# LayerNorm statistics: aggregation moved from VectorE to GpSimd, with the normalise chain rewritten

A Trainium2 kernel in raw Bass, reviewed for correctness before it was run.

## The reference

~~~python
import numpy as np
import jax
import jax.numpy as jnp
def _softmax(x, axis=-1):
    return jax.nn.softmax(x, axis=axis)
def _gelu(x):
    return jax.nn.gelu(x, approximate=True)
def _silu(x):
    return jax.nn.silu(x)
def _sigmoid(x):
    return jax.nn.sigmoid(x)
def _layernorm(x, axis=-1, eps=1e-05):
    m = jnp.mean(x, axis=axis, keepdims=True)
    v = jnp.var(x, axis=axis, keepdims=True)
    return (x - m) / jnp.sqrt(v + eps)
def _scatter_add(tgt, idx, src, axis=0):
    return tgt.at[idx].add(src)
def _segment_sum(src, seg, n):
    return jax.ops.segment_sum(src, seg, n)
kernel_name = 'mk_conv_seq_d2_conv_nhwc256_r2_46553b'
def setup_inputs(seed: int=0):
    np.random.seed(seed)
    _w = jnp.asarray
    def _rec_inputs():
        import jax
        import jax.numpy as jnp
        _gk = jax.random.key(seed)
        x = -0.0002091 + 1 * jax.random.normal(jax.random.fold_in(_gk, 1), (32, 56, 56, 128), jnp.float32)
        return x
    x = _rec_inputs()
    def _L0_conv_setup():
        import jax, jax.numpy as jnp
        import numpy as np
        from jax import lax
        EPS = 0.001
        CARDINALITY = 32
        DN = ('NHWC', 'HWIO', 'NHWC')
        def _bn(x, gamma, beta, mean, var):
            return (x - mean) * lax.rsqrt(var + EPS) * gamma + beta
        key = jax.random.key(seed)
        ks = jax.random.split(key, 8)
        B, H, W = (32, 56, 56)
        F = 32
        mid = 2 * F
        cout = 4 * F
        x = jax.random.normal(ks[0], (B, H, W, cout), jnp.float32)
        w1 = jax.random.normal(ks[1], (1, 1, cout, mid), jnp.float32) * 0.05
        w2 = jax.random.normal(ks[2], (3, 3, mid // CARDINALITY, mid), jnp.float32) * 0.05
        w3 = jax.random.normal(ks[3], (1, 1, mid, cout), jnp.float32) * 0.05
        def bn_params(k, c):
            k1, k2, k3, k4 = jax.random.split(k, 4)
            gamma = 1.0 + 0.1 * jax.random.normal(k1, (c,), jnp.float32)
            beta = 0.1 * jax.random.normal(k2, (c,), jnp.float32)
            mean = 0.1 * jax.random.normal(k3, (c,), jnp.float32)
            var = jax.random.uniform(k4, (c,), jnp.float32) + 0.5
            return (gamma, beta, mean, var)
        g1, b1, m1, v1 = bn_params(ks[4], mid)
        g2, b2, m2, v2 = bn_params(ks[5], mid)
        g3, b3, m3, v3 = bn_params(ks[6], cout)
        return dict(x=x, w1=w1, g1=g1, b1=b1, m1=m1, v1=v1, w2=w2, g2=g2, b2=b2, m2=m2, v2=v2, w3=w3, g3=g3, b3=b3, m3=m3, v3=v3)
    _L0_conv_all = _L0_conv_setup()
    _L0_conv_in = {k: v for k, v in _L0_conv_all.items() if k in ('w1', 'g1', 'b1', 'm1', 'v1', 'w2', 'g2', 'b2', 'm2', 'v2', 'w3', 'g3', 'b3', 'm3', 'v3')}
    del _L0_conv_all
    def _L1_conv_setup():
        import jax, jax.numpy as jnp
        import numpy as np
        WS = (7, 7)
        SS = (3, 3)
        NUM_HEADS = 8
        NEG = -1000000000.0
        def _rel_index(ws):
            Wh, Ww = ws
            ch, cw = np.meshgrid(np.arange(Wh), np.arange(Ww), indexing='ij')
            coords = np.stack([ch, cw]).reshape(2, -1)
            rel = coords[:, :, None] - coords[:, None, :]
            rel = rel.transpose(1, 2, 0).astype(np.int64)
            rel[..., 0] += Wh - 1
            rel[..., 1] += Ww - 1
            rel[..., 0] *= 2 * Ww - 1
            return rel.sum(-1)
        def _swin_mask(H, W, ws, ss):
            img = np.zeros((H, W))
            hs = (slice(0, -ws[0]), slice(-ws[0], -ss[0]), slice(-ss[0], None)) if 0 < ss[0] < ws[0] else (slice(None),)
            wsl = (slice(0, -ws[1]), slice(-ws[1], -ss[1]), slice(-ss[1], None)) if 0 < ss[1] < ws[1] else (slice(None),)
            cnt = 0
            for h in hs:
                for w in wsl:
                    img[h, w] = cnt
                    cnt += 1
            m = img.reshape(H // ws[0], ws[0], W // ws[1], ws[1]).transpose(0, 2, 1, 3).reshape(-1, ws[0] * ws[1])
            diff = m[:, None, :] - m[:, :, None]
            return np.where(diff != 0, NEG, 0.0).astype(np.float32)
        def _coords_table(ws, h_times, ws_scalar, ws_scalar2, pow_para):
            Wh, Ww = ws
            ch = jnp.arange(-(Wh - 1), Wh, dtype=jnp.float32) / max(Wh - 1, 1)
            cw = jnp.arange(-(Ww - 1), Ww, dtype=jnp.float32) / max(Ww - 1, 1)
            tab = jnp.stack(jnp.meshgrid(ch, cw, indexing='ij'), axis=-1)
            tab = tab * h_times
            tab = jnp.sign(tab) * jnp.power(jnp.abs(tab) * ws_scalar + 1e-06, pow_para) / ws_scalar2
            return tab.reshape(-1, 2)
        def _ln(x, w, b):
            mu = x.mean(-1, keepdims=True)
            var = x.var(-1, keepdims=True)
            return (x - mu) / jnp.sqrt(var + 1e-05) * w + b
        key = jax.random.key(seed)
        ks = jax.random.split(key, 8)
        B, H, W, C = (32, 56, 56, 128)
        hid = 4 * C
        s = 0.02
        return {'x': jax.random.normal(ks[0], (B, H, W, C), jnp.float32), 'norm1_w': jnp.ones((C,), jnp.float32), 'norm1_b': jnp.zeros((C,), jnp.float32), 'qkv_w': jax.random.normal(ks[1], (3 * C, C), jnp.float32) * s, 'proj_w': jax.random.normal(ks[2], (C, C), jnp.float32) * s, 'proj_b': jnp.zeros((C,), jnp.float32), 'cpb_w1': jax.random.normal(ks[3], (256, 2), jnp.float32) * s, 'cpb_b1': jnp.zeros((256,), jnp.float32), 'cpb_w2': jax.random.normal(ks[4], (NUM_HEADS, 256), jnp.float32) * s, 'h_times': jnp.asarray(2.0, jnp.float32), 'pow_para': jnp.asarray(0.0, jnp.float32), 'ws_scalar': jnp.asarray(1.0, jnp.float32), 'ws_scalar2': jnp.asarray(2.0, jnp.float32), 'norm2_w': jnp.ones((C,), jnp.float32), 'norm2_b': jnp.zeros((C,), jnp.float32), 'fc1_w': jax.random.normal(ks[5], (hid, C), jnp.float32) * s, 'fc1_b': jnp.zeros((hid,), jnp.float32), 'fc2_w': jax.random.normal(ks[6], (C, hid), jnp.float32) * s, 'fc2_b': jnp.zeros((C,), jnp.float32)}
    _L1_conv_all = _L1_conv_setup()
    _L1_conv_in = {k: v for k, v in _L1_conv_all.items() if k in ('norm1_w', 'norm1_b', 'qkv_w', 'proj_w', 'proj_b', 'cpb_w1', 'cpb_b1', 'cpb_w2', 'h_times', 'pow_para', 'ws_scalar', 'ws_scalar2', 'norm2_w', 'norm2_b', 'fc1_w', 'fc1_b', 'fc2_w', 'fc2_b')}
    del _L1_conv_all
    return {'x': x, 'L0_conv_w1': _L0_conv_in['w1'], 'L0_conv_g1': _L0_conv_in['g1'], 'L0_conv_b1': _L0_conv_in['b1'], 'L0_conv_m1': _L0_conv_in['m1'], 'L0_conv_v1': _L0_conv_in['v1'], 'L0_conv_w2': _L0_conv_in['w2'], 'L0_conv_g2': _L0_conv_in['g2'], 'L0_conv_b2': _L0_conv_in['b2'], 'L0_conv_m2': _L0_conv_in['m2'], 'L0_conv_v2': _L0_conv_in['v2'], 'L0_conv_w3': _L0_conv_in['w3'], 'L0_conv_g3': _L0_conv_in['g3'], 'L0_conv_b3': _L0_conv_in['b3'], 'L0_conv_m3': _L0_conv_in['m3'], 'L0_conv_v3': _L0_conv_in['v3'], 'L1_conv_norm1_w': _L1_conv_in['norm1_w'], 'L1_conv_norm1_b': _L1_conv_in['norm1_b'], 'L1_conv_qkv_w': _L1_conv_in['qkv_w'], 'L1_conv_proj_w': _L1_conv_in['proj_w'], 'L1_conv_proj_b': _L1_conv_in['proj_b'], 'L1_conv_cpb_w1': _L1_conv_in['cpb_w1'], 'L1_conv_cpb_b1': _L1_conv_in['cpb_b1'], 'L1_conv_cpb_w2': _L1_conv_in['cpb_w2'], 'L1_conv_h_times': _L1_conv_in['h_times'], 'L1_conv_pow_para': _L1_conv_in['pow_para'], 'L1_conv_ws_scalar': _L1_conv_in['ws_scalar'], 'L1_conv_ws_scalar2': _L1_conv_in['ws_scalar2'], 'L1_conv_norm2_w': _L1_conv_in['norm2_w'], 'L1_conv_norm2_b': _L1_conv_in['norm2_b'], 'L1_conv_fc1_w': _L1_conv_in['fc1_w'], 'L1_conv_fc1_b': _L1_conv_in['fc1_b'], 'L1_conv_fc2_w': _L1_conv_in['fc2_w'], 'L1_conv_fc2_b': _L1_conv_in['fc2_b']}
def reference(x, L0_conv_w1, L0_conv_g1, L0_conv_b1, L0_conv_m1, L0_conv_v1, L0_conv_w2, L0_conv_g2, L0_conv_b2, L0_conv_m2, L0_conv_v2, L0_conv_w3, L0_conv_g3, L0_conv_b3, L0_conv_m3, L0_conv_v3, L1_conv_norm1_w, L1_conv_norm1_b, L1_conv_qkv_w, L1_conv_proj_w, L1_conv_proj_b, L1_conv_cpb_w1, L1_conv_cpb_b1, L1_conv_cpb_w2, L1_conv_h_times, L1_conv_pow_para, L1_conv_ws_scalar, L1_conv_ws_scalar2, L1_conv_norm2_w, L1_conv_norm2_b, L1_conv_fc1_w, L1_conv_fc1_b, L1_conv_fc2_w, L1_conv_fc2_b):
    import jax
    import jax.numpy as jnp
    def _L0_conv_ref(x, w1, g1, b1, m1, v1, w2, g2, b2, m2, v2, w3, g3, b3, m3, v3):
        import jax, jax.numpy as jnp
        import numpy as np
        from jax import lax
        EPS = 0.001
        CARDINALITY = 32
        DN = ('NHWC', 'HWIO', 'NHWC')
        def _bn(x, gamma, beta, mean, var):
            return (x - mean) * lax.rsqrt(var + EPS) * gamma + beta
        h = lax.conv_general_dilated(x, w1, (1, 1), 'SAME', dimension_numbers=DN)
        h = jax.nn.relu(_bn(h, g1, b1, m1, v1))
        h = lax.conv_general_dilated(h, w2, (1, 1), 'SAME', feature_group_count=CARDINALITY, dimension_numbers=DN)
        h = jax.nn.relu(_bn(h, g2, b2, m2, v2))
        h = lax.conv_general_dilated(h, w3, (1, 1), 'SAME', dimension_numbers=DN)
        h = _bn(h, g3, b3, m3, v3)
        return jax.nn.relu(h + x)
    def _L1_conv_ref(x, norm1_w, norm1_b, qkv_w, proj_w, proj_b, cpb_w1, cpb_b1, cpb_w2, h_times, pow_para, ws_scalar, ws_scalar2, norm2_w, norm2_b, fc1_w, fc1_b, fc2_w, fc2_b):
        import jax, jax.numpy as jnp
        import numpy as np
        WS = (7, 7)
        SS = (3, 3)
        NUM_HEADS = 8
        NEG = -1000000000.0
        def _rel_index(ws):
            Wh, Ww = ws
            ch, cw = np.meshgrid(np.arange(Wh), np.arange(Ww), indexing='ij')
            coords = np.stack([ch, cw]).reshape(2, -1)
            rel = coords[:, :, None] - coords[:, None, :]
            rel = rel.transpose(1, 2, 0).astype(np.int64)
            rel[..., 0] += Wh - 1
            rel[..., 1] += Ww - 1
            rel[..., 0] *= 2 * Ww - 1
            return rel.sum(-1)
        def _swin_mask(H, W, ws, ss):
            img = np.zeros((H, W))
            hs = (slice(0, -ws[0]), slice(-ws[0], -ss[0]), slice(-ss[0], None)) if 0 < ss[0] < ws[0] else (slice(None),)
            wsl = (slice(0, -ws[1]), slice(-ws[1], -ss[1]), slice(-ss[1], None)) if 0 < ss[1] < ws[1] else (slice(None),)
            cnt = 0
            for h in hs:
                for w in wsl:
                    img[h, w] = cnt
                    cnt += 1
            m = img.reshape(H // ws[0], ws[0], W // ws[1], ws[1]).transpose(0, 2, 1, 3).reshape(-1, ws[0] * ws[1])
            diff = m[:, None, :] - m[:, :, None]
            return np.where(diff != 0, NEG, 0.0).astype(np.float32)
        def _coords_table(ws, h_times, ws_scalar, ws_scalar2, pow_para):
            Wh, Ww = ws
            ch = jnp.arange(-(Wh - 1), Wh, dtype=jnp.float32) / max(Wh - 1, 1)
            cw = jnp.arange(-(Ww - 1), Ww, dtype=jnp.float32) / max(Ww - 1, 1)
            tab = jnp.stack(jnp.meshgrid(ch, cw, indexing='ij'), axis=-1)
            tab = tab * h_times
            tab = jnp.sign(tab) * jnp.power(jnp.abs(tab) * ws_scalar + 1e-06, pow_para) / ws_scalar2
            return tab.reshape(-1, 2)
        def _ln(x, w, b):
            mu = x.mean(-1, keepdims=True)
            var = x.var(-1, keepdims=True)
            return (x - mu) / jnp.sqrt(var + 1e-05) * w + b
        B, H, W, C = x.shape
        h = NUM_HEADS
        d = C // h
        scale = d ** (-0.5)
        nWh, nWw = (H // WS[0], W // WS[1])
        nW = nWh * nWw
        N = WS[0] * WS[1]
        shortcut = x
        y = _ln(x, norm1_w, norm1_b)
        y = jnp.roll(y, (-SS[0], -SS[1]), axis=(1, 2))
        win = y.reshape(B, nWh, WS[0], nWw, WS[1], C).transpose(0, 1, 3, 2, 4, 5).reshape(B * nW, N, C)
        qkv = (win @ qkv_w.T).reshape(B * nW, N, 3, h, d).transpose(2, 0, 3, 1, 4)
        q, k, v = (qkv[0], qkv[1], qkv[2])
        attn = jnp.einsum('bhnd,bhmd->bhnm', q, k) * scale
        tab = _coords_table(WS, jax.nn.softplus(h_times), jax.nn.softplus(ws_scalar), jax.nn.softplus(ws_scalar2), jax.nn.sigmoid(pow_para))
        tb = jax.nn.relu(tab @ cpb_w1.T + cpb_b1) @ cpb_w2.T
        idx = jnp.asarray(_rel_index(WS))
        bias = tb[idx.reshape(-1)].reshape(N, N, h).transpose(2, 0, 1)
        attn = attn + bias[None]
        mask = jnp.asarray(_swin_mask(H, W, WS, SS))
        attn = attn.reshape(B, nW, h, N, N) + mask[None, :, None]
        attn = jax.nn.softmax(attn.reshape(B * nW, h, N, N), axis=-1)
        out = jnp.einsum('bhnm,bhmd->bhnd', attn, v).transpose(0, 2, 1, 3).reshape(B * nW, N, C)
        out = out @ proj_w.T + proj_b
        out = out.reshape(B, nWh, nWw, WS[0], WS[1], C).transpose(0, 1, 3, 2, 4, 5).reshape(B, H, W, C)
        out = jnp.roll(out, (SS[0], SS[1]), axis=(1, 2))
        x = shortcut + out
        z = _ln(x, norm2_w, norm2_b)
        z = jax.nn.gelu(z @ fc1_w.T + fc1_b, approximate=False) @ fc2_w.T + fc2_b
        return x + z
    def _gn(v, G=32, eps=1e-05):
        B_, H_, W_, C_ = v.shape
        g = v.reshape(B_, H_, W_, G, C_ // G)
        m = jnp.mean(g, axis=(1, 2, 4), keepdims=True)
        s = jnp.var(g, axis=(1, 2, 4), keepdims=True)
        return ((g - m) / jnp.sqrt(s + eps)).reshape(v.shape)
    def _ln_c(v, eps=1e-06):
        m = jnp.mean(v, axis=-1, keepdims=True)
        s = jnp.var(v, axis=-1, keepdims=True)
        return (v - m) / jnp.sqrt(s + eps)
    def _ln_t(v, eps=1e-05):
        m = jnp.mean(v, axis=-1, keepdims=True)
        s = jnp.var(v, axis=-1, keepdims=True)
        return (v - m) / jnp.sqrt(s + eps)
    def _to_tokens(v):
        B_, H_, W_, C_ = v.shape
        return v.reshape(B_, H_ * W_, C_)
    def _from_tokens(t, like):
        return t.reshape(like.shape)
    x = _L0_conv_ref(x, L0_conv_w1, L0_conv_g1, L0_conv_b1, L0_conv_m1, L0_conv_v1, L0_conv_w2, L0_conv_g2, L0_conv_b2, L0_conv_m2, L0_conv_v2, L0_conv_w3, L0_conv_g3, L0_conv_b3, L0_conv_m3, L0_conv_v3)
    x = _L1_conv_ref(x, L1_conv_norm1_w, L1_conv_norm1_b, L1_conv_qkv_w, L1_conv_proj_w, L1_conv_proj_b, L1_conv_cpb_w1, L1_conv_cpb_b1, L1_conv_cpb_w2, L1_conv_h_times, L1_conv_pow_para, L1_conv_ws_scalar, L1_conv_ws_scalar2, L1_conv_norm2_w, L1_conv_norm2_b, L1_conv_fc1_w, L1_conv_fc1_b, L1_conv_fc2_w, L1_conv_fc2_b)
    return x
_drawn_inputs = setup_inputs
def setup_inputs(seed=0):
    import zlib
    import numpy as np
    out = dict(_drawn_inputs(seed))
    spreads = {'L1_conv_norm1_w': (1.0, 0.6),
     'L1_conv_norm1_b': (0.0, 0.8),
     'L1_conv_proj_b': (0.0, 0.1),
     'L1_conv_cpb_b1': (0.0, 2.0),
     'L1_conv_norm2_w': (1.0, 0.6),
     'L1_conv_norm2_b': (0.0, 2.0),
     'L1_conv_fc1_b': (0.0, 0.638),
     'L1_conv_fc2_b': (0.0, 0.1)}
    factors = {'L0_conv_w1': 2.81,
     'L0_conv_g1': 8.0,
     'L0_conv_b1': 8.0,
     'L0_conv_m1': 8.0,
     'L0_conv_v1': 8.0,
     'L0_conv_g2': 8.0,
     'L0_conv_v2': 8.0,
     'L0_conv_g3': 6.162,
     'L0_conv_v3': 3.496,
     'L1_conv_qkv_w': 3.404,
     'L1_conv_proj_w': 3.391,
     'L1_conv_cpb_w1': 35.611,
     'L1_conv_cpb_w2': 48.101}
    for name, (base, spread) in spreads.items():
        noise = np.random.default_rng([zlib.crc32(name.encode()), seed]).standard_normal(out[name].shape)
        drawn = base * np.exp(spread * noise) if base else spread * noise
        out[name] = jnp.asarray(drawn.astype(out[name].dtype))
    for name, factor in factors.items():
        out[name] = (out[name] * factor).astype(out[name].dtype)
    return out
~~~

## The kernel before

This version passed the check below.

Parts that the change does not touch are left out, as marked.

~~~python
import numpy as np
from collections import namedtuple
from contextlib import ExitStack
import concourse.bass as bass
from concourse import mybir
B, H, W, C = 32, 56, 56, 128
MID = 64
TAPS = 9
HEADS, D = 8, 16
WIN, SHIFT = 7, 3
N = WIN * WIN
STRIPS = H // WIN
WINS = W // WIN
PAIRS = WINS // 2
PT = 2 * N
ST = WINS * N
NS = B * STRIPS
QUADS = 4
HID = 4 * C
HC = HID // 128
REL = (2 * WIN - 1) ** 2
CPB = 256
BN_EPS, LN_EPS = 1e-3, 1e-5
NEG = -1e9
ROWS = 8
CHUNKS = H // ROWS
CT = 2 * W
TILES = ROWS * W // CT
CHT = ROWS * W
HP = W + 2
BPAIRS = B // 2
LEAD = 4
MOVES = PAIRS + 1
def shape_constants():
# ... lines 35 to 37 left out
    grid = np.stack([np.tile(g, 2 * WIN - 1), np.repeat(g, 2 * WIN - 1)], 0)
    c["coords"] = np.ascontiguousarray(grid[:, ::-1])
    img = np.zeros((H, W))
    cuts = (slice(0, -WIN), slice(-WIN, -SHIFT), slice(-SHIFT, None))
    for a, hs in enumerate(cuts):
        for b, ws in enumerate(cuts):
            img[hs, ws] = 3 * a + b
    m = img.reshape(STRIPS, WIN, WINS, WIN).transpose(0, 2, 3, 1).reshape(STRIPS, WINS, N)
    mask = np.where(m[:, :, None, :] != m[:, :, :, None], NEG, 0.0).astype(np.float32)
    both = mask[[0, STRIPS - 1]].transpose(2, 0, 1, 3)
    c["winmask"] = np.ascontiguousarray(np.concatenate([both, both], 0)).reshape(PT, 2 * WINS * N)
    ch = np.arange(C)
    c["headmask"] = np.stack([(ch // D % 2 == hh) * np.float32(D ** -0.5) for hh in range(2)], 1).astype(np.float32)
    row = np.arange(PT) // N
    c["vmask"] = np.broadcast_to((row[:, None, None] == (np.arange(HEADS) // 2 % 2)[None, :, None]),
                                 (PT, HEADS, D)).astype(np.float32).reshape(PT, HEADS * D)
    i, o = np.arange(2 * MID)[:, None], np.arange(2 * MID)[None, :]
    c["groupmask"] = (i // 2 == o // 2).astype(np.float32)
    return c
class Strip:
    def __init__(self, k, c):
        self.k, self.c = k, c
        self.fixed = isinstance(k, int)
        self.n = c if self.fixed else 2 * k + c
        self.u = c % 2
        self.half = c // 2 if self.fixed else k + c // 2
    def back(self, d):
        return Strip(self.k, self.c - d)
    def there(self):
        return not self.fixed or 0 <= self.c < NS
def wait(e, sem, value):
    if not isinstance(value, int) or value > 0:
        e.wait_ge(sem, value)
def over_strips(e, body):
    for c in range(3):
        body(Strip(0, c))
    with e.Fori(0, (NS - 4) // 2) as k:
        body(Strip(k, 3))
        body(Strip(k, 4))
    for c in range(NS - 1, NS + 3):
        body(Strip(0, c))
def over_chunks(e, step):
    with e.Fori(0, BPAIRS) as gp:
        for c in range(CHUNKS + 2):
            step(gp, c)
PREP = ["abs", "exp", "ln", "positive", "softplus", "denominator", "sigmoid", "recip", "product", "magnitude",
        "sign", "scaled", "exponent", "power", "signed", "tab", "hidden_ps", "hidden", "table_ps", "table",
        "half", "bn_var", "bn_rstd", "bn_scale", "bn_shift", "bn_bias",
        "b3_var", "b3_rstd", "b3_scale", "b3_shift", "b3_bias", "w3", "w2", "border", "ones", "pads"]
def program(nc, a, out):
    fp32 = mybir.dt.float32
    ALU = mybir.AluOpType
    ACT = mybir.ActivationFunctionType
    AX = mybir.AxisListType
    ctx = ExitStack()
    with ctx:
        def sb(name, shape):
            return ctx.enter_context(nc.sbuf_tensor(name, shape, fp32))
        def sem(name):
            return ctx.enter_context(nc.semaphore(name))
        x1_dram = nc.dram_tensor("x1_scratch", (B, H + SHIFT, W, C), fp32, kind="Internal").ap()
        tb_dram = nc.dram_tensor("tb_scratch", (HEADS, REL), fp32, kind="Internal").ap()
        ident = sb("ident_sb", [128, 128])
        headmask = sb("headmask_sb", [C, 2])
        vmask = sb("vmask_sb", [PT, HEADS, D])
        winmask = sb("winmask_sb", [PT, 2, WINS, N])
        groupmask = sb("groupmask_sb", [128, 2, MID])
        w1 = sb("w1_sb", [C, MID])
        w2raw = sb("w2raw", [128, TAPS, MID])
        w2 = sb("w2_sb", [128, TAPS, 2, MID])
        w3 = sb("w3_sb", [128, C])
        bn = sb("bn", [128, 4, 2])
        bn_var, bn_rstd, bn_scale, bn_shift, bn_bias = [sb(f"bn_{i}", [128, 2]) for i in range(5)]
        b3 = sb("b3", [128, 4, C])
        b3_var, b3_rstd, b3_scale, b3_shift, b3_bias = [sb(f"b3_{i}", [128, C]) for i in range(5)]
        wqkv = sb("wqkv", [C, 3 * C])
        wproj = sb("wproj", [C, C])
        projb = sb("projb", [PT, C])
        ln = sb("ln", [C, 4])
        fc1 = sb("fc1", [C, HID])
        fc1b = sb("fc1b", [128, HC])
        fc2 = sb("fc2", [128, HC, C])
        fc2b = sb("fc2b", [PT, C])
        half = sb("half", [128, C])
        cpbw1 = sb("cpbw1", [2, CPB])
        cpbb1 = sb("cpbb1", [128, CPB // 128])
        cpbw2 = sb("cpbw2", [128, CPB // 128, HEADS])
        par = sb("par", [2, 4])
        par_abs, par_exp, par_ln, par_pos, par_sp = [sb(f"par_{i}", [2, 4]) for i in range(5)]
        sig_den, sig, ws2_recip = [sb(f"par1_{i}", [2, 1]) for i in range(3)]
        coords = sb("coords_sb", [2, REL])
        t_prod, t_mag, t_sign, t_scaled, t_exp, t_pow, t_signed, tab = [sb(f"tab{i}", [2, REL]) for i in range(8)]
        hid = sb("hid", [128, CPB // 128, REL])
        tb = sb("tb", [HEADS, REL])
        relb = sb("relb", [PT, QUADS, N])
        biasm = sb("biasm", [PT, 2, QUADS, WINS, N])
        xc = sb("xc", [CT, CHUNKS, 2, TILES, C])
        xct = sb("xct", [C, 2, CHT])
        h1 = sb("h1", [128, HP, HP])
        h2 = sb("h2", [128, 2, CHT])
        x1 = sb("x1", [PT, 2, PAIRS, C])
        xn = sb("xn", [PT, PAIRS, C])
        res1 = sb("res1", [PT, 2, PAIRS, C])
        res2 = sb("res2", [PT, 2, PAIRS, C])
        st = [sb(f"stats{i}", [PT, PAIRS, 6]) for i in range(2)]
        mv = [sb(f"meanvar{i}", [PT, PAIRS, 2]) for i in range(2)]
        var, rstd, negm, shift = [[sb(f"{n}{i}", [PT, PAIRS]) for i in range(2)]
                                  for n in ("var", "rstd", "negm", "shift")]
        xt = sb("xt", [C, WINS, 2, N])
        qm = sb("qm", [C, WINS, 2, N])
        kt = sb("kt", [C, WINS, N])
        vb = sb("vb", [PT, 2, WINS, HEADS, D + 1])
        sc = sb("sc", [PT, 2, 2, WINS, 2, N])
        mx = sb("mx", [PT, 2, WINS, 2])
        pt = sb("pt", [PT, WINS, 2, 2, 64])
        rsum = sb("rsum", [128, PAIRS, HEADS])
        on = sb("on", [128, PAIRS, C])
        ot = sb("ot", [C, PAIRS, PT])
        x2 = sb("x2", [PT, PAIRS, C])
        z = sb("z", [PT, PAIRS, C])
        zt = sb("zt", [C, ST])
        g = sb("g", [128, HC, ST])
        y = sb("y", [PT, 2, PAIRS, C])
        bank = [ctx.enter_context(nc.psum_tensor(f"bank{i}", [128, 512], fp32)) for i in range(8)]
        RA, RB, RC = bank[4], bank[5:7], bank[7]
        A_JOBS = 3
        B_JOBS = 5
        C_JOBS = 6
        wload, prep, tb_store, tb_load = sem("wload"), sem("prep"), sem("tb_store"), sem("tb_load")
        xc_in = [sem(f"xc_in{c}") for c in range(CHUNKS)]
        xc_out = [sem(f"xc_out{c}") for c in range(CHUNKS)]
        xct_ps = [sem(f"xct_ps{m}") for m in range(2)]
        xct_sb = [sem(f"xct_sb{m}") for m in range(2)]
        conv3_ps = [sem(f"conv3_ps{m}") for m in range(2)]
        xc_biased, xc_summed, xc_relu = sem("xc_biased"), sem("xc_summed"), sem("xc_relu")
        conv1_ps, h1_sb, conv2_ps, h2_sb = sem("conv1_ps"), sem("h1_sb"), sem("conv2_ps"), sem("h2_sb")
        biasm_done = sem("biasm_done")
        x1_in = [sem(f"x1_in{u}") for u in range(2)]
        y_out = [sem(f"y_out{u}") for u in range(2)]
        stats = [sem(f"stats_sem{i}") for i in range(2)]
        aggr = [sem(f"aggr{i}") for i in range(2)]
        small = [sem(f"small{i}") for i in range(2)]
        xn_sb, z_sb, res1_sb, res2_sb = sem("xn_sb"), sem("z_sb"), sem("res1_sb"), sem("res2_sb")
        a_full, a_out, c_full, c_out = sem("a_full"), sem("a_out"), sem("c_full"), sem("c_out")
        b_full = [sem(f"b_full{j}") for j in range(2)]
        b_out = [sem(f"b_out{j}") for j in range(2)]
        s_full, s_out, max_done, sub_done, exp_done = [sem(n) for n in
                                                       ("s_full", "s_out", "max_done", "sub_done", "exp_done")]
        rsum_done = sem("rsum_done")
        LOADS = []
        def b_before(t, job):
            if job == 0:
                return B_JOBS * t.n - (B_JOBS - 1)
            return B_JOBS * t.n + job + (1 if t.back(-1).there() else 0)
        def y_stored(u, n):
            return 16 * MOVES * n + (16 * MOVES * (WIN - 1) * (n // (STRIPS // 2)) if u else 0)
        block_ = ctx.enter_context(nc.Block())
        def at(e, name):
            wait(e, prep, PREP.index(name))
        @block_.sync
        def _(sp):
            def load(dst, src):
                LOADS.append(dst)
                sp.dma_start(dst, src).then_inc(wload, 16)
            def everywhere(name, parts, n=C):
                return bass.AP(tensor=a[name].tensor, offset=0, ap=[[0, parts], [1, n]])
            def column(name):
                return a[name].rearrange("(p o) -> p o", o=1)
            load(ident[:], a["ident"])
            load(w1[:], a["w1"])
            load(groupmask[:], a["groupmask"].rearrange("p (m o) -> p m o", m=2))
            for t in range(TAPS):
                load(w2raw[:, t, :], bass.AP(tensor=a["w2"].tensor, offset=t * 2 * MID,
                                             ap=[[0, MID], [MID, 2], [1, MID]]))
            for k in range(2):
                load(w3[MID * k:MID * k + MID, :], a["w3"])
                for l in range(2):
                    for i, nm in enumerate("gbmv"):
                        load(bn[MID * k:MID * k + MID, i, l:l + 1], column(f"{nm}{l + 1}"))
            for i, nm in enumerate("gbmv"):
                load(b3[:, i, :], everywhere(f"{nm}3", 128))
            load(headmask[:], a["headmask"])
            load(vmask[:], a["vmask"].rearrange("p (h d) -> p h d", h=HEADS))
            load(winmask[:].rearrange("p a w m -> p (a w m)"), a["winmask"])
            load(wqkv[:], a["qkv_wT"])
            load(wproj[:], a["proj_wT"])
            load(fc1[:], a["fc1_wT"])
# ... lines 225 to 255 left out
            for hh in range(2):
                for nj in range(WIN):
                    for ni in range(WIN):
                        first = REL - 1 - ((nj + WIN - 1) * (2 * WIN - 1) + ni + WIN - 1)
                        src = bass.AP(tensor=tb_dram.tensor, offset=hh * REL + first,
                                      ap=[[2 * REL, QUADS], [2 * WIN - 1, WIN], [1, WIN]])
                        n = hh * N + nj * WIN + ni
                        sp.dma_start(relb[n:n + 1], src) \
                            .then_inc(tb_load, 16)
            with sp.Fori(0, BPAIRS - 1) as gp:
# ... lines 266 to 275 left out
            def columns(p):
                c0 = 2 * WIN * p + SHIFT
                if p < PAIRS - 1:
                    return [(c0, 0, 2 * WIN)]
                return [(c0, 0, W - c0), (0, W - c0, 2 * WIN - (W - c0))]
# ... lines 281 to 283 left out
            def load_strip(img, s, u):
                n = STRIPS * img + s
                wait(sp, xn_sb, n - 1)
                wait(sp, res1_sb, n - 1)
                for p in range(PAIRS):
                    for c, j0, nj in columns(p):
                        sp.dma_start(x1[WIN * j0:WIN * (j0 + nj), u, p, :],
                                     block(x1_dram, img, WIN * s + SHIFT, c, nj)).then_inc(x1_in[u], 16)
            def store_strip(img, s, u, last=False):
                sp.wait_ge(c_out, C_JOBS * (STRIPS * img + s + 1))
                for p in range(PAIRS):
                    for c, j0, nj in columns(p):
                        if not last:
# ... lines 297 to 318 left out
        def _(pe):
# ... lines 320 to 380 left out
            pe.wait_ge(xc_summed, 2 * CHUNKS * BPAIRS)
            def to_channels(t, ring, src, full):
                for p in range(PAIRS):
                    mm = nc.tensor.transpose(ring[:, PT * p:PT * p + PT], src[:, p, :], ident[0:PT, 0:PT])
                mm.then_inc(full, 1)
            def values(t, j):
# ... lines 387 to 428 left out
            def attention_out(t):
                wait(pe, b_out[0], b_before(t, 4))
                wait(pe, b_out[1], b_before(t, 4))
                for p in range(PAIRS):
                    mm = nc.tensor.transpose(RB[0][:, 128 * p:128 * p + 128], on[:, p, :], ident[:])
                mm.then_inc(b_full[0], 1)
            def projection(t):
                wait(pe, b_out[0], b_before(t, 5))
                for p in range(PAIRS):
                    mm = nc.tensor.matmul(RB[1][0:PT, C * p:C * p + C], ot[:, p, :], wproj[:],
                                          start=True, stop=True)
# ... lines 440 to 444 left out
            def mlp_out(t):
                wait(pe, c_out, C_JOBS * t.n + 5)
                for p in range(PAIRS):
                    for c in range(HC):
                        mm = nc.tensor.matmul(RC[0:PT, C * p:C * p + C], g[:, c, PT * p:PT * p + PT],
# ... lines 450 to 494 left out
        def _(act):
            def step(name, *args, **kw):
                at(act, name)
                nc.scalar.activation(*args, **kw).then_inc(prep, 1)
            act.wait_ge(wload, 16 * len(LOADS))
            step("abs", par_abs[:, 0:3], par[:, 0:3], ACT.Abs)
            at(act, "exp")
            nc.scalar.activation(par_exp[:, 3:4], par[:, 3:4], ACT.Exp, scale=-1.0)
            nc.scalar.activation(par_exp[:, 0:3], par_abs[:, 0:3], ACT.Exp, scale=-1.0).then_inc(prep, 1)
            step("ln", par_ln[:, 0:3], par_exp[:, 0:3], ACT.Ln, bias=1.0)
            step("magnitude", t_mag[:], t_prod[:], ACT.Abs)
            step("sign", t_sign[:], t_prod[:], ACT.Sign)
            at(act, "hidden")
            for c in range(CPB // 128):
                i = nc.scalar.activation(hid[:, c, :], bank[c][:, 0:REL], ACT.Relu, bias=cpbb1[:, c:c + 1])
            i.then_inc(prep, 1)
            step("table", tb[:], bank[2][0:HEADS, 0:REL], ACT.Copy)
            act.wait_ge(prep, len(PREP))
            def xct_out(gp, c):
# ... lines 514 to 517 left out
            def h1_out(gp, c):
                act.wait_ge(conv1_ps, CHUNKS * gp + c + 1)
                nc.scalar.activation(h1[:, 1 + ROWS * c:1 + ROWS * c + ROWS, 1:1 + W],
                                     bank[2][:, 0:CHT].rearrange("p (r w) -> p r w", w=W), ACT.Relu,
                                     scale=bn_scale[:, 0:1], bias=bn_bias[:, 0:1]).then_inc(h1_sb, 1)
            def h2_out(gp, c):
                n = CHUNKS * gp + c
                act.wait_ge(conv2_ps, n + 1)
                act.wait_ge(conv3_ps[1], n if c == 0 else CHUNKS * gp + max(c - 1, 0))
                nc.scalar.activation(h2[:, c % 2, :], bank[3][:, 0:CHT], ACT.Relu,
                                     scale=bn_scale[:, 1:2], bias=bn_bias[:, 1:2]).then_inc(h2_sb, 1)
            def relu_out(gp, c):
                n = CHUNKS * gp + c
# ... lines 531 to 545 left out
            def xt_out(t):
                act.wait_ge(a_full, A_JOBS * t.n + 1)
                for v in range(2):
                    i = nc.scalar.activation(xt[:, :, v, :], RA[:, 0:ST].rearrange("c (w n) -> c w n", n=N),
                                             ACT.Identity, scale=ln[:, 0:1], bias=ln[:, 1:2])
                i.then_inc(a_out, 1)
            def q_out(t):
# ... lines 553 to 561 left out
            def zt_out(t):
                act.wait_ge(c_full, C_JOBS * t.n + 1)
                nc.scalar.activation(zt[:], RC[:, 0:ST], ACT.Identity, scale=ln[:, 2:3],
                                     bias=ln[:, 3:4]).then_inc(c_out, 1)
            def gelu(t, j):
                act.wait_ge(c_full, C_JOBS * t.n + 2 + j)
                nc.scalar.activation(g[:, j, :], RC[:, 0:ST], ACT.Gelu, bias=fc1b[:, j:j + 1]).then_inc(c_out, 1)
            def pt_out(t, j):
                act.wait_ge(b_full[j % 2], b_before(t, 1 + j // 2) + 1)
                nc.scalar.activation(pt[:, 2 * j:2 * j + 2, :, :, 0:N].rearrange("p v r h n -> p (v r h) n"),
                                     RB[j % 2][0:PT, 0:4 * PT].rearrange("p (b n) -> p b n", n=N),
                                     ACT.Copy).then_inc(b_out[j % 2], 1)
            def ot_out(t):
                act.wait_ge(b_full[0], b_before(t, 4) + 1)
                wait(act, b_full[1], b_before(t, 4))
                nc.scalar.activation(ot[:].rearrange("c p (v n) -> c (p v) n", v=2),
                                     RB[0][:].rearrange("c (w n) -> c w n", n=64)[:, :, 0:N],
                                     ACT.Copy).then_inc(b_out[0], 1)
            def exponentials(t):
                for r in range(2):
                    act.wait_ge(sub_done, 2 * t.n + r + 1)
                    half_sc = sc[:, t.u, r].rearrange("p w q m -> p (w q m)")
                    i = nc.scalar.activation(half_sc, half_sc, ACT.Exp)
                i.then_inc(exp_done, 1)
            def strips(t):
                t1, t3 = t.back(1), t.back(3)
                if t.there():
                    xt_out(t)
                if t3.there():
                    zt_out(t3)
                if t.there():
                    q_out(t)
                if t3.there():
                    gelu(t3, 0)
                if t.there():
                    k_out(t)
                if t3.there():
                    gelu(t3, 1)
                if t1.there():
                    pt_out(t1, 0)
                if t3.there():
                    gelu(t3, 2)
                if t1.there():
                    pt_out(t1, 1)
                    pt_out(t1, 2)
                if t3.there():
                    gelu(t3, 3)
                if t1.there():
                    pt_out(t1, 3)
                    ot_out(t1)
                if t.there():
                    exponentials(t)
            over_strips(act, strips)
        def norm_stats(dve, i, t, src):
            for p in range(PAIRS):
                ins = nc.vector.bn_stats(st[i][:, p, :], src[:, p, :])
            ins.then_inc(stats[i], 1)
            dve.wait_ge(stats[i], t.n + 1)
            for p in range(PAIRS):
                ins = nc.vector.bn_aggr(mv[i][:, p, :], st[i][:, p, :])
            ins.then_inc(aggr[i], 1)
        @block_.vector
        def _(dve):
            def step(name, f, *args, **kw):
                at(dve, name)
                f(*args, **kw).then_inc(prep, 1)
            V = nc.vector
            step("positive", V.tensor_scalar, par_pos[:, 0:3], par[:, 0:3], 0.0, None, ALU.max)
            step("softplus", V.tensor_tensor, out=par_sp[:, 0:3], in0=par_pos[:, 0:3], in1=par_ln[:, 0:3], op=ALU.add)
            step("denominator", V.tensor_scalar, sig_den[:], par_exp[:, 3:4], 1.0, None, ALU.add)
            step("sigmoid", V.reciprocal, sig[:], sig_den[:])
            step("recip", V.reciprocal, ws2_recip[:], par_sp[:, 2:3])
            step("product", V.tensor_scalar, t_prod[:], coords[:], par_sp[:, 0:1], None, ALU.mult)
            step("scaled", V.tensor_scalar, t_scaled[:], t_mag[:], par_sp[:, 1:2], 1e-6, ALU.mult, ALU.add)
            step("exponent", V.tensor_copy, t_exp[:], sig[:].to_broadcast([2, REL]))
            step("signed", V.tensor_tensor, out=t_signed[:], in0=t_sign[:], in1=t_pow[:], op=ALU.mult)
            step("tab", V.tensor_scalar, tab[:], t_signed[:], ws2_recip[:], None, ALU.mult)
            at(dve, "w2")
            for t in range(TAPS):
                i = V.tensor_tensor(out=w2[:, t], in0=w2raw[:, t].unsqueeze(1).to_broadcast([128, 2, MID]),
                                    in1=groupmask[:], op=ALU.mult)
            i.then_inc(prep, 1)
            step("border", V.memset, h1[:], 0.0)
            at(dve, "ones")
            for u in range(2):
                i = V.tensor_copy(vb[:, u, :, :, D], vmask[:, :, 0].unsqueeze(1).to_broadcast([PT, WINS, HEADS]))
            i.then_inc(prep, 1)
            step("pads", V.memset, pt[:, :, :, :, N:64].rearrange("p w r h n -> p (w r h) n"), 1.0)
            dve.wait_ge(prep, len(PREP))
            def xct_out(gp, c):
                n = CHUNKS * gp + c
                dve.wait_ge(xct_ps[1], n + 1)
                dve.wait_ge(conv1_ps, n)
                V.tensor_copy(xct[:, 1, :], bank[1][:, 0:CHT]).then_inc(xct_sb[1], 1)
            def sum_out(gp, c):
                n = CHUNKS * gp + c
                dve.wait_ge(xc_biased, n + 1)
                for m in range(2):
                    dve.wait_ge(conv3_ps[m], n + 1)
                    x_m = xc[:, c, m].rearrange("p t c -> p (t c)")
                    V.tensor_tensor(out=x_m, in0=bank[4 + m][0:CT, :], in1=x_m, op=ALU.add).then_inc(xc_summed, 1)
            def convs(gp, c):
                if c == 0:
                    xct_out(gp, 0)
                if c + 1 < CHUNKS:
                    xct_out(gp, c + 1)
                if c >= 2:
                    sum_out(gp, c - 2)
            over_chunks(dve, convs)
            dve.wait_ge(tb_load, 16 * PT)
            for kind in range(2):
                for q in range(QUADS):
                    i = V.tensor_tensor(out=biasm[:, kind, q], in0=winmask[:, kind],
                                        in1=relb[:, q].unsqueeze(1).to_broadcast([PT, WINS, N]), op=ALU.add)
            i.then_inc(biasm_done, 1)
            dve.wait_ge(biasm_done, 1)
            def v_out(t, j):
                dve.wait_ge(b_full[j], b_before(t, 0) + 1 if t.c or not t.fixed else 1)
                V.tensor_tensor(out=vb[:, t.u, 4 * j:4 * j + 4, :, 0:D],
                                in0=RB[j][0:PT, :].rearrange("p (w h d) -> p w h d", w=4, h=HEADS),
                                in1=vmask[:].unsqueeze(1).to_broadcast([PT, 4, HEADS, D]),
                                op=ALU.mult).then_inc(b_out[j], 1)
            def biased(t):
                dve.wait_ge(s_full, t.n + 1)
                for q in range(QUADS):
                    if t.u == 0:
                        b = biasm[:, 0, q]
                    elif t.fixed:
                        b = biasm[:, int(t.n % STRIPS == STRIPS - 1), q]
                    else:
                        b = biasm[:, bass.ds((t.half % (STRIPS // 2)) // (STRIPS // 2 - 1), 1), q]
                        b = b.rearrange("p o w m -> p (o w) m")
                    V.tensor_tensor(out=sc[:, t.u, q // 2, :, q % 2, :],
                                    in0=bank[q][0:PT, 0:ST].rearrange("p (w m) -> p w m", m=N),
                                    in1=b, op=ALU.add).then_inc(s_out, 1)
            def maxima(t):
                wait(dve, sub_done, 2 * t.n)
                for r in range(2):
                    dve.wait_ge(s_out, QUADS * t.n + 2 * r + 2)
                    V.reduce_max(mx[:, r].rearrange("p w q -> p (w q)"),
                                 sc[:, t.u, r].rearrange("p w q m -> p (w q) m"), AX.X).then_inc(max_done, 1)
            def normalise(t, j):
                dve.wait_ge(b_full[j], b_before(t, 3) + 1)
                wait(dve, b_full[0], b_before(t.back(1), 5) if not (t.fixed and t.c == 0) else 0)
                o = RB[j][:, 0:2 * HEADS * (D + 1)].rearrange("p (k h d) -> p k h d", k=2, h=HEADS)
                V.reciprocal(rsum[:, 2 * j:2 * j + 2, :], o[:, :, :, D]).then_inc(rsum_done, 1)
                dve.wait_ge(rsum_done, 2 * t.n + j + 1)
                V.tensor_tensor(out=on[:, 2 * j:2 * j + 2, :].rearrange("p k (h d) -> p k h d", h=HEADS),
                                in0=o[:, :, :, 0:D],
                                in1=rsum[:, 2 * j:2 * j + 2, :].unsqueeze(3).to_broadcast([128, 2, HEADS, D]),
                                op=ALU.mult).then_inc(b_out[j], 1)
            def x1_stats(t):
                dve.wait_ge(x1_in[t.u], 16 * MOVES * (t.half + 1))
                wait(dve, xn_sb, t.n)
                norm_stats(dve, 0, t, x1[:, t.u])
            def x2_out(t):
                dve.wait_ge(b_full[1], b_before(t, 4) + 1)
                dve.wait_ge(res1_sb, t.n + 1)
                wait(dve, res2_sb, t.n)
                V.tensor_tensor(out=x2[:].rearrange("p k c -> p (k c)"), in0=RB[1][0:PT, :],
                                in1=res1[:, t.u].rearrange("p k c -> p (k c)"), op=ALU.add).then_inc(b_out[1], 1)
                dve.wait_ge(b_out[1], b_before(t, 5))
                norm_stats(dve, 1, t, x2)
            def y_sum(t):
                dve.wait_ge(c_full, C_JOBS * t.n + 6)
                wait(dve, y_out[t.u], y_stored(t.u, t.half))
                dve.wait_ge(res2_sb, t.n + 1)
                V.tensor_tensor(out=y[:, t.u].rearrange("p k c -> p (k c)"), in0=RC[0:PT, :],
                                in1=res2[:, t.u].rearrange("p k c -> p (k c)"), op=ALU.add).then_inc(c_out, 1)
            x1_stats(Strip(0, 0))
            def strips(t):
                t1, t3, ahead = t.back(1), t.back(3), t.back(-1)
                if t.there():
                    v_out(t, 0)
                    v_out(t, 1)
                    biased(t)
                    maxima(t)
                if ahead.there():
                    x1_stats(ahead)
                if t1.there():
                    normalise(t1, 0)
                    normalise(t1, 1)
                if t3.there():
                    y_sum(t3)
                if t1.there():
                    x2_out(t1)
            over_strips(dve, strips)
        @block_.gpsimd
        def _(pool):
            P = nc.gpsimd
            def step(name, f, *args, **kw):
                at(pool, name)
                f(*args, **kw).then_inc(prep, 1)
            def tt(o, x, y_, op):
                return P.tensor_tensor(out=o, in0=x, in1=y_, op=op)
            step("power", tt, t_pow[:], t_scaled[:], t_exp[:], ALU.pow)
            step("half", P.memset, half[:], -0.5)
            for n, v, shift_, rstd_, scale_, bias_, q in (
                    ("bn", bn, bn_shift, bn_rstd, bn_scale, bn_bias, bn_var),
                    ("b3", b3, b3_shift, b3_rstd, b3_scale, b3_bias, b3_var)):
                step(f"{n}_var", P.tensor_scalar, q[:], v[:, 3], BN_EPS, None, ALU.add)
                step(f"{n}_rstd", tt, rstd_[:], q[:], half[:, 0:q.shape[1]], ALU.pow)
                step(f"{n}_scale", tt, scale_[:], v[:, 0], rstd_[:], ALU.mult)
                step(f"{n}_shift", tt, shift_[:], v[:, 2], scale_[:], ALU.mult)
                step(f"{n}_bias", tt, bias_[:], v[:, 1], shift_[:], ALU.subtract)
            step("w3", tt, w3[:], w3[:], b3_scale[:], ALU.mult)
            def convs(gp, c):
                if c < CHUNKS:
                    n = CHUNKS * gp + c
                    pool.wait_ge(xct_ps[1], n + 1)
                    x_c = xc[:, c].rearrange("p m t c -> p (m t) c")
                    P.tensor_tensor(out=x_c, in0=x_c, in1=b3_bias[0:CT].unsqueeze(1).to_broadcast(
                        [CT, 2 * TILES, C]), op=ALU.add).then_inc(xc_biased, 1)
            pool.wait_ge(prep, len(PREP))
            over_chunks(pool, convs)
            def norm(i, t, src, dst, done, res, res_done, bias):
                pool.wait_ge(aggr[i], t.n + 1)
                P.tensor_scalar(var[i][:], mv[i][:, :, 1], LN_EPS, None, ALU.add)
                P.tensor_scalar(negm[i][:], mv[i][:, :, 0], -1.0, None, ALU.mult).then_inc(small[i], 1)
                pool.wait_ge(small[i], 3 * t.n + 1)
                tt(rstd[i][:], var[i][:], half[0:PT, 0:PAIRS], ALU.pow).then_inc(small[i], 1)
                pool.wait_ge(small[i], 3 * t.n + 2)
                tt(shift[i][:], negm[i][:], rstd[i][:], ALU.mult).then_inc(small[i], 1)
                pool.wait_ge(small[i], 3 * t.n + 3)
                for p in range(PAIRS):
                    ins = P.tensor_scalar(dst[:, p, :], src[:, p, :], rstd[i][:, p:p + 1], shift[i][:, p:p + 1],
                                          ALU.mult, ALU.add)
                ins.then_inc(done, 1)
                P.tensor_tensor(out=res, in0=src, in1=bias[:].unsqueeze(1).to_broadcast([PT, PAIRS, C]),
                                op=ALU.add).then_inc(res_done, 1)
            def norm1(t):
                wait(pool, a_full, A_JOBS * (t.n - 1) + 1)
                wait(pool, b_out[1], b_before(t.back(2), 5) if not t.fixed or t.c >= 2 else 0)
                norm(0, t, x1[:, t.u], xn, xn_sb, res1[:, t.u], res1_sb, projb)
            def norm2(t):
                wait(pool, c_full, C_JOBS * (t.n - 1) + 1)
                wait(pool, c_out, C_JOBS * (t.n - 1))
                norm(1, t, x2[:], z, z_sb, res2[:, t.u], res2_sb, fc2b)
            def subtract(t):
                for r in range(2):
                    pool.wait_ge(max_done, 2 * t.n + r + 1)
                    s_r = sc[:, t.u, r].rearrange("p w q m -> p (w q) m")
                    m_r = mx[:, r].rearrange("p w q -> p (w q)").unsqueeze(2)
                    P.tensor_tensor(out=s_r, in0=s_r, in1=m_r.to_broadcast([PT, 2 * WINS, N]),
                                    op=ALU.subtract).then_inc(sub_done, 1)
            norm1(Strip(0, 0))
            def strips(t):
                t1, ahead = t.back(1), t.back(-1)
                if t.there():
                    subtract(t)
                if ahead.there():
                    norm1(ahead)
                if t1.there():
                    norm2(t1)
            over_strips(pool, strips)
_OUT = (B, H, W, C)
def kernel(**inputs):
    import concourse.bacc as bacc
    from concourse.bass_utils import run_bass_kernel_spmd as run
    def arr(name):
        return np.ascontiguousarray(inputs[name])
    arrays = {"x": arr("x")}
    for i in "123":
        for v in "gbmv":
            arrays[v + i] = arr(f"L0_conv_{v}{i}")
    arrays["w1"] = arr("L0_conv_w1").reshape(C, MID)
    arrays["w2"] = arr("L0_conv_w2").reshape(-1)
    arrays["w3"] = arr("L0_conv_w3").reshape(MID, C)
    for v in ("norm1_w", "norm1_b", "norm2_w", "norm2_b", "proj_b", "fc1_b", "fc2_b", "cpb_b1"):
        arrays[v] = arr("L1_conv_" + v)
    for v in ("h_times", "pow_para", "ws_scalar", "ws_scalar2"):
        arrays[v] = arr("L1_conv_" + v).reshape(1)
    for v in ("qkv_w", "proj_w", "fc1_w", "fc2_w", "cpb_w1", "cpb_w2"):
        arrays[v + "T"] = np.ascontiguousarray(arr("L1_conv_" + v).T)
    arrays.update(shape_constants())
    nc = bacc.Bacc("TRN2", target_bir_lowering=False, num_devices=1)
    handles = {n: nc.dram_tensor("in_" + n, v.shape, mybir.dt.float32, kind="ExternalInput").ap()
               for n, v in arrays.items()}
    out = nc.dram_tensor("out_x", _OUT, mybir.dt.float32, kind="ExternalOutput").ap()
# ... lines 841 to 844 left out
~~~

## The change

The change removes `bn_aggr` and its semaphore wait from VectorE. VectorE now only runs `bn_stats`, and GpSimd combines the even and odd halves itself: mean as half the sum of the two means, variance as the summed deviations over `C` plus a quarter of the squared mean difference. The intermediates sit in one packed tile, `lnp`, and a six-step `small` chain orders them. The residual-plus-bias add is issued as soon as the chain ends, followed by the four normalising instructions.

~~~diff
--- before.py
+++ after.py
@@ -81,9 +81,9 @@
         for c in range(CHUNKS + 2):
             step(gp, c)
 PREP = ["abs", "exp", "ln", "positive", "softplus", "denominator", "sigmoid", "recip", "product", "magnitude",
         "sign", "scaled", "exponent", "power", "signed", "tab", "hidden_ps", "hidden", "table_ps", "table",
-        "half", "bn_var", "bn_rstd", "bn_scale", "bn_shift", "bn_bias",
+        "half", "quarter", "bn_var", "bn_rstd", "bn_scale", "bn_shift", "bn_bias",
         "b3_var", "b3_rstd", "b3_scale", "b3_shift", "b3_bias", "w3", "w2", "border", "ones", "pads"]
 def program(nc, a, out):
     fp32 = mybir.dt.float32
     ALU = mybir.AluOpType
@@ -118,8 +118,9 @@
         fc1b = sb("fc1b", [128, HC])
         fc2 = sb("fc2", [128, HC, C])
         fc2b = sb("fc2b", [PT, C])
         half = sb("half", [128, C])
+        quarter = sb("quarter", [PT, PAIRS])
         cpbw1 = sb("cpbw1", [2, CPB])
         cpbb1 = sb("cpbb1", [128, CPB // 128])
         cpbw2 = sb("cpbw2", [128, CPB // 128, HEADS])
         par = sb("par", [2, 4])
@@ -139,11 +140,9 @@
         xn = sb("xn", [PT, PAIRS, C])
         res1 = sb("res1", [PT, 2, PAIRS, C])
         res2 = sb("res2", [PT, 2, PAIRS, C])
         st = [sb(f"stats{i}", [PT, PAIRS, 6]) for i in range(2)]
-        mv = [sb(f"meanvar{i}", [PT, PAIRS, 2]) for i in range(2)]
-        var, rstd, negm, shift = [[sb(f"{n}{i}", [PT, PAIRS]) for i in range(2)]
-                                  for n in ("var", "rstd", "negm", "shift")]
+        lnp = [sb(f"lnp{i}", [PT, 10, PAIRS]) for i in range(2)]
         xt = sb("xt", [C, WINS, 2, N])
         qm = sb("qm", [C, WINS, 2, N])
         kt = sb("kt", [C, WINS, N])
         vb = sb("vb", [PT, 2, WINS, HEADS, D + 1])
@@ -161,8 +160,9 @@
         bank = [ctx.enter_context(nc.psum_tensor(f"bank{i}", [128, 512], fp32)) for i in range(8)]
         RA, RB, RC = bank[4], bank[5:7], bank[7]
         A_JOBS = 3
         B_JOBS = 5
+        SMALL = 6
         C_JOBS = 6
         wload, prep, tb_store, tb_load = sem("wload"), sem("prep"), sem("tb_store"), sem("tb_load")
         xc_in = [sem(f"xc_in{c}") for c in range(CHUNKS)]
         xc_out = [sem(f"xc_out{c}") for c in range(CHUNKS)]
@@ -174,9 +174,8 @@
         biasm_done = sem("biasm_done")
         x1_in = [sem(f"x1_in{u}") for u in range(2)]
         y_out = [sem(f"y_out{u}") for u in range(2)]
         stats = [sem(f"stats_sem{i}") for i in range(2)]
-        aggr = [sem(f"aggr{i}") for i in range(2)]
         small = [sem(f"small{i}") for i in range(2)]
         xn_sb, z_sb, res1_sb, res2_sb = sem("xn_sb"), sem("z_sb"), sem("res1_sb"), sem("res2_sb")
         a_full, a_out, c_full, c_out = sem("a_full"), sem("a_out"), sem("c_full"), sem("c_out")
         b_full = [sem(f"b_full{j}") for j in range(2)]
@@ -611,16 +610,12 @@
                     ot_out(t1)
                 if t.there():
                     exponentials(t)
             over_strips(act, strips)
-        def norm_stats(dve, i, t, src):
+        def norm_stats(i, t, src):
             for p in range(PAIRS):
                 ins = nc.vector.bn_stats(st[i][:, p, :], src[:, p, :])
             ins.then_inc(stats[i], 1)
-            dve.wait_ge(stats[i], t.n + 1)
-            for p in range(PAIRS):
-                ins = nc.vector.bn_aggr(mv[i][:, p, :], st[i][:, p, :])
-            ins.then_inc(aggr[i], 1)
         @block_.vector
         def _(dve):
             def step(name, f, *args, **kw):
                 at(dve, name)
@@ -712,17 +707,17 @@
                                 op=ALU.mult).then_inc(b_out[j], 1)
             def x1_stats(t):
                 dve.wait_ge(x1_in[t.u], 16 * MOVES * (t.half + 1))
                 wait(dve, xn_sb, t.n)
-                norm_stats(dve, 0, t, x1[:, t.u])
+                norm_stats(0, t, x1[:, t.u])
             def x2_out(t):
                 dve.wait_ge(b_full[1], b_before(t, 4) + 1)
                 dve.wait_ge(res1_sb, t.n + 1)
                 wait(dve, res2_sb, t.n)
                 V.tensor_tensor(out=x2[:].rearrange("p k c -> p (k c)"), in0=RB[1][0:PT, :],
                                 in1=res1[:, t.u].rearrange("p k c -> p (k c)"), op=ALU.add).then_inc(b_out[1], 1)
                 dve.wait_ge(b_out[1], b_before(t, 5))
-                norm_stats(dve, 1, t, x2)
+                norm_stats(1, t, x2)
             def y_sum(t):
                 dve.wait_ge(c_full, C_JOBS * t.n + 6)
                 wait(dve, y_out[t.u], y_stored(t.u, t.half))
                 dve.wait_ge(res2_sb, t.n + 1)
@@ -755,8 +750,9 @@
             def tt(o, x, y_, op):
                 return P.tensor_tensor(out=o, in0=x, in1=y_, op=op)
             step("power", tt, t_pow[:], t_scaled[:], t_exp[:], ALU.pow)
             step("half", P.memset, half[:], -0.5)
+            step("quarter", P.memset, quarter[:], 0.25)
             for n, v, shift_, rstd_, scale_, bias_, q in (
                     ("bn", bn, bn_shift, bn_rstd, bn_scale, bn_bias, bn_var),
                     ("b3", b3, b3_shift, b3_rstd, b3_scale, b3_bias, b3_var)):
                 step(f"{n}_var", P.tensor_scalar, q[:], v[:, 3], BN_EPS, None, ALU.add)
@@ -774,22 +770,33 @@
                         [CT, 2 * TILES, C]), op=ALU.add).then_inc(xc_biased, 1)
             pool.wait_ge(prep, len(PREP))
             over_chunks(pool, convs)
             def norm(i, t, src, dst, done, res, res_done, bias):
-                pool.wait_ge(aggr[i], t.n + 1)
-                P.tensor_scalar(var[i][:], mv[i][:, :, 1], LN_EPS, None, ALU.add)
-                P.tensor_scalar(negm[i][:], mv[i][:, :, 0], -1.0, None, ALU.mult).then_inc(small[i], 1)
-                pool.wait_ge(small[i], 3 * t.n + 1)
-                tt(rstd[i][:], var[i][:], half[0:PT, 0:PAIRS], ALU.pow).then_inc(small[i], 1)
-                pool.wait_ge(small[i], 3 * t.n + 2)
-                tt(shift[i][:], negm[i][:], rstd[i][:], ALU.mult).then_inc(small[i], 1)
-                pool.wait_ge(small[i], 3 * t.n + 3)
+                _, mean_e, dev_e, _, mean_o, dev_o = [st[i][:, :, k] for k in range(6)]
+                sum_, dif, dev, dif2, dev_eps, dif4, var, negm, rstd, shift = [lnp[i][:, k] for k in range(10)]
+                pool.wait_ge(stats[i], t.n + 1)
+                tt(sum_, mean_e, mean_o, ALU.add)
+                tt(dif, mean_e, mean_o, ALU.subtract)
+                tt(dev, dev_e, dev_o, ALU.add).then_inc(small[i], 1)
+                pool.wait_ge(small[i], SMALL * t.n + 1)
+                tt(dif2, dif, dif, ALU.mult)
+                P.tensor_scalar(dev_eps, dev, 1.0 / C, LN_EPS, ALU.mult, ALU.add)
+                tt(negm, sum_, half[0:PT, 0:PAIRS], ALU.mult).then_inc(small[i], 1)
+                pool.wait_ge(small[i], SMALL * t.n + 2)
+                tt(dif4, dif2, quarter[:], ALU.mult).then_inc(small[i], 1)
+                pool.wait_ge(small[i], SMALL * t.n + 3)
+                tt(var, dif4, dev_eps, ALU.add).then_inc(small[i], 1)
+                pool.wait_ge(small[i], SMALL * t.n + 4)
+                tt(rstd, var, half[0:PT, 0:PAIRS], ALU.pow).then_inc(small[i], 1)
+                pool.wait_ge(small[i], SMALL * t.n + 5)
+                tt(shift, negm, rstd, ALU.mult).then_inc(small[i], 1)
+                pool.wait_ge(small[i], SMALL * t.n + 6)
+                P.tensor_tensor(out=res, in0=src, in1=bias[:].unsqueeze(1).to_broadcast([PT, PAIRS, C]),
+                                op=ALU.add).then_inc(res_done, 1)
                 for p in range(PAIRS):
-                    ins = P.tensor_scalar(dst[:, p, :], src[:, p, :], rstd[i][:, p:p + 1], shift[i][:, p:p + 1],
+                    ins = P.tensor_scalar(dst[:, p, :], src[:, p, :], rstd[:, p:p + 1], shift[:, p:p + 1],
                                           ALU.mult, ALU.add)
                 ins.then_inc(done, 1)
-                P.tensor_tensor(out=res, in0=src, in1=bias[:].unsqueeze(1).to_broadcast([PT, PAIRS, C]),
-                                op=ALU.add).then_inc(res_done, 1)
             def norm1(t):
                 wait(pool, a_full, A_JOBS * (t.n - 1) + 1)
                 wait(pool, b_out[1], b_before(t.back(2), 5) if not t.fixed or t.c >= 2 else 0)
                 norm(0, t, x1[:, t.u], xn, xn_sb, res1[:, t.u], res1_sb, projb)
~~~

## The check

The check is the build for the chip, then a run in the instruction-level simulator with its race detector on. The run must end, and the outputs must be finite and agree with the reference within bounds. The ways it can end:

A. it passes
B. a data race: two accesses to the same memory (SBUF, PSUM or DRAM) that nothing orders, a PSUM bank conflict among them
C. a semaphore race: a wait that different increments can meet, or an increment or clear that is not ordered with a wait and can change what the wait sees
D. deadlock or hang: instructions wait on each other for ever, whether the build finds the cycle, the simulator stops, or the run times out
E. NaN or inf turns up in an output or on the way
F. wrong values: finite, but they differ from the reference by more than the check allows
G. a read of memory that was never written or still holds another tile's data, or an access out of bounds
H. the build refuses the kernel: no space, an operand or instruction that the hardware rules do not allow, or a check of the builder such as low-precision accumulation
I. the chip stops the program with an error

## The review, before the run

**Numerics and layout.** The code reads `bn_stats` as count, mean and summed squared deviation for the even and then the odd elements. With 64 elements on each side, mean = (me+mo)/2 and var = (De+Do)/128 + (me−mo)²/4. `negm` uses `half`, which holds −0.5, so its sign is right. `dev_eps` carries `LN_EPS` once. The formula is sound if the third field is count times variance, as `1.0 / C` assumes.

**`small` counts.** `dev`, `negm`, `dif4`, `var`, `rstd` and `shift` each increment once, which makes six per strip. The waits run from `SMALL * t.n + 1` to `+ 6`. Unsignalled instructions such as `sum_`, `dif` and `dif2` precede a signalled one on the same engine. The old code used that pattern for `var` before `negm`, and it passed.

**`prep`.** `"quarter"` follows `"half"` in both `PREP` and the GpSimd order, and adds one increment. All waits use `PREP.index` or `len(PREP)`. Safe.

**Space and shapes.** The new tiles add about 144 bytes per partition to roughly 168 KB. All the small operands are `[PT, PAIRS]`. Safe.

**`st[i]` read-after-write and reuse.** GpSimd waits `stats[i]` at `t.n + 1`. All its reads of `st` finish before the `small` chain ends, so before both `res` and `dst`. `x1_stats` waits `xn_sb` and `x2_out` waits `res2_sb`, so either covers `st`. Safe.

**`x1` reuse.** `load_strip` waits on both `xn_sb` and `res1_sb`, so the order of the two GpSimd results does not matter. Safe.

**`xn`, `z`, `res1`, `res2` overwrites.** `norm1` and `norm2` take their `a_full`, `b_out`, `c_full` and `c_out` waits before `norm` starts. Unchanged.

**`x2` reuse: least trusted.** `x2` has one buffer. VectorE writes it in `x2_out(t)`. GpSimd reads it twice in `norm2`: once in the residual add and once in the four `tensor_scalar` instructions that make `z`. The only direct guard on the overwrite is `wait(dve, res2_sb, t.n)`.

Before, the residual add came last, so `res2_sb` also implied that the `z` reads were over. Now `.then_inc(res_done, 1)` fires first, and the four reads `src[:, p, :]` follow. `res2_sb >= t.n` therefore says nothing about the `z` reads of strip t.n−1.

An indirect path could still close this. In trip n, VectorE runs `x2_out` for strip n−1, which needs the `z` reads of strip n−2 finished.
- `maxima` waits `sub_done >= 2n`. That is `subtract(n-1)`, which GpSimd issues before `norm2(n-2)`.
- `x1_stats(ahead)` waits `xn_sb >= n+1`. That is `norm1(n)`, also issued before `norm2(n-2)`.
- `y_sum(t3)` waits `res2_sb >= n-2`, which is older still.
- The projection of n−1 passes through ACT's `ot_out(t1)`, which precedes `exponentials(t)`. So `sub_done` from `subtract(n)` does not reach it.
- PE's use of `z` is hidden, but ACT's `zt_out(t3)` places it at strip n−3 in trip n. That gives `z_sb >= n-2`, where n−1 is needed.

VectorE never waits on `z_sb`. The Trainium skill's page "Trainium Architecture — The Big Picture" says engines run in parallel and synchronise only through semaphores, so a usual time gap does not order them. The first case is strip 1: `res2_sb >= 1` allows the write of `x2` while GpSimd may still be reading strip 0 for `z`. A detector that follows semaphore order should report write-after-read on `x2`.

**Deadlock.** No wait was added that depends on later work, and removing `aggr` only shortens a dependency.

Chances: A 8%, B 84%, C 1%, D 1%, E 1%, F 3%, G 1%, H 1%, I 0%.
Forecast: B

## The result

The version failed with a data race.

~~~text
RaceCondition: Single-core race (core 0)
WRITE(x2) without proper synchronization with prior op READ(x2) which is Pool instruction #192, but this WRITE is only synchronized with Pool instructions through #191.
Prior Instruction I-3687 :  PL TensorScalarPtr out=[dt.float32@z_set:[[512, 98], [1, 128]]] in=[dt.float32@x2_set:[[512, 98], [1, 128]], dt.float32@lnp1_set+32:[[40, 98], [1, 1]], dt.float32@lnp1_set+36:[[40, 98], [1, 1]]] op0=AluOpType.mult reverse0=False op1=AluOpType.add reverse1=False apply_transpose=False is_tensor_scalar_addr=False is_scalar_tensor_tensor=False is_tensor_tensor_scan=False negate_second_output=False 
Current Instruction I-3247 : DVE TensorTensor wait:S[res2_sb]>=1 out=[dt.float32@x2_set:[[512, 98], [1, 512]]] in=[dt.float32@bank6_set:[[512, 98], [1, 512]], dt.float32@res1_set+512:[[1024, 98], [1, 512]]] op=AluOpType.add  update:S[b_out1]++1
~~~

## The repair

A later version passed the same check. Against the failing version:

~~~diff
--- before.py
+++ after.py
@@ -706,19 +706,19 @@
                                 in1=rsum[:, 2 * j:2 * j + 2, :].unsqueeze(3).to_broadcast([128, 2, HEADS, D]),
                                 op=ALU.mult).then_inc(b_out[j], 1)
             def x1_stats(t):
                 dve.wait_ge(x1_in[t.u], 16 * MOVES * (t.half + 1))
                 wait(dve, xn_sb, t.n)
                 norm_stats(0, t, x1[:, t.u])
             def x2_out(t):
                 dve.wait_ge(b_full[1], b_before(t, 4) + 1)
                 dve.wait_ge(res1_sb, t.n + 1)
-                wait(dve, res2_sb, t.n)
+                wait(dve, z_sb, t.n)
                 V.tensor_tensor(out=x2[:].rearrange("p k c -> p (k c)"), in0=RB[1][0:PT, :],
                                 in1=res1[:, t.u].rearrange("p k c -> p (k c)"), op=ALU.add).then_inc(b_out[1], 1)
                 dve.wait_ge(b_out[1], b_before(t, 5))
                 norm_stats(1, t, x2)
             def y_sum(t):
                 dve.wait_ge(c_full, C_JOBS * t.n + 6)
                 wait(dve, y_out[t.u], y_stored(t.u, t.half))
                 dve.wait_ge(res2_sb, t.n + 1)
                 V.tensor_tensor(out=y[:, t.u].rearrange("p k c -> p (k c)"), in0=RC[0:PT, :],
~~~

## Why

**The cause.** `norm` now issues the residual add, which signals `res_done`, before the four normalising instructions that signal `done`. For `norm2` these are `res2_sb` and `z_sb`, and both parts read `x2`. The consumer's guard on the single-buffered `x2` did not change: `x2_out` still has `wait(dve, res2_sb, t.n)`.

Before the change, the add was the last GpSimd instruction of `norm`. A raised `res2_sb` then meant that the four `src[:, p, :]` reads issued ahead of it were also done. After the change, of the same `norm2`, it means only that the chain and the add are done.

**How the message arises.** The writer carries `wait:S[res2_sb]>=1`, so `t.n` is 1. Its `res1_set+512` operand is the `u = 1` half of `res1`, which agrees. It is `x2_out` of strip 1.

The reader is a `TensorScalarPtr` over the first 128 columns of `x2`, writing the first 128 of `z`. Its scalars are `lnp1` at +32 and +36, that is, index 8 (`rstd`) and index 9 (`shift`) times `PAIRS` = 4. It is the `p = 0` instruction of `norm2` for strip 0.

That instruction directly follows the add in GpSimd order. The message fits: Pool #192 is the read, and #191, the last one covered, is the add.

**No other path closes it.** `x2_out` of strip 1 runs in the third strip body, `c = 2`. The preceding GpSimd body, `c = 1`, issues `subtract` of strip 1, then `norm1` of strip 2, then `norm2` of strip 0.

The latest of VectorE's other direct waits on GpSimd up to that write are these:
- `maxima` of strip 2 needs `sub_done >= 4`, which `subtract` of strip 1 reaches.
- `x1_stats` of strip 3 needs `xn_sb >= 3`, which `norm1` of strip 2 reaches.
- `x2_out` needs `res1_sb >= 2`, which `norm1` of strip 1 reaches.

All of these precede `norm2` of strip 0. The body of PE's program is mostly left out. The tool's "only synchronized with Pool instructions through #191" shows that the wait on `b_full[1]` brings no later ordering either.

**The repair.** One line differs: `wait(dve, z_sb, t.n)` replaces the `res2_sb` wait. `z_sb` is raised by the last of the four reads of `x2`. The residual add stands earlier in the same engine's order, so this one wait covers every GpSimd read of the previous strip's `x2`. It also covers `st[1]`, which the `small` chain finished reading earlier still. The new wait is the missing order itself, so this is a cure. `y_sum` keeps its own `res2_sb` wait for `res2`.

**What has no part in the fault.** The packed `lnp`, `quarter`, the six-step `small` chain, the removed `aggr` and the new variance formula stay untouched in the repaired version, which passes. On the `norm1` side the same reorder did no harm, because `load_strip` waits on both `xn_sb` and `res1_sb` before refilling `x1`.

Moving the add back behind the loop should also restore the old guarantee (not run). No run shows whether the failing version would have produced wrong values, since the run shown ends in the race.

## On a chip

Yes, potentially: if VectorE reached `x2_out` while GpSimd was still normalising the previous strip, `z` could mix the new strip's `x2` with the old strip's `rstd` and `shift`, and nothing in the kernel would detect it. This rests on the code and on the Trainium skill's page "Trainium Architecture — The Big Picture", which says the engines run in parallel and synchronise only through semaphores. How often the timing would allow it on a chip was not run.

## The review in hindsight

The review was right, down to the buffer, the two instructions and the first strip. The deciding step was asking what the unchanged guard still proves: "`res2_sb >= t.n` therefore says nothing about the `z` reads of strip t.n−1." It then listed three of VectorE's other waits on GpSimd, leaving out `res1_sb`, and found each of them too old, instead of trusting the usual time gap.

One link was weaker than it read. The review took PE's use of `z` from "ACT's `zt_out(t3)` places it at strip n−3 in trip n". Where ACT drains the bank does not limit how early PE waits on `z_sb`. PE could have waited for strip 0's `z` before the projection of strip 1, and `b_full[1]` would then have carried that order to VectorE. The lines that settle this are left out, and the tool's "only synchronized with Pool instructions through #191" settled it instead. The forecast did not suffer.

## What to carry to other kernels

When instructions on one engine change order, list every semaphore they raise and ask again what each count proves. On one in-order compute engine, a signal on the last reader also vouches for the readers before it, but it does not cover a reader that is placed after it. For each reused tile, the overwrite must be ordered after the last reader on every engine in the new order. Check each consumer separately: here the refill of `x1`, which waited on both semaphores, stayed safe, and the write of `x2`, which waited on the earlier signal alone, raced.
